# Third context-projection buffer and a reshuffled scratch layout in the gated cross-attention front end

A Trainium2 kernel in raw Bass, reviewed for correctness before it was run.

## The reference

~~~python
import numpy as np
import jax
import jax.numpy as jnp
def _softmax(x, axis=-1):
    return jax.nn.softmax(x, axis=axis)
def _gelu(x):
    return jax.nn.gelu(x, approximate=True)
def _silu(x):
    return jax.nn.silu(x)
def _sigmoid(x):
    return jax.nn.sigmoid(x)
def _layernorm(x, axis=-1, eps=1e-05):
    m = jnp.mean(x, axis=axis, keepdims=True)
    v = jnp.var(x, axis=axis, keepdims=True)
    return (x - m) / jnp.sqrt(v + eps)
def _scatter_add(tgt, idx, src, axis=0):
    return tgt.at[idx].add(src)
def _segment_sum(src, seg, n):
    return jax.ops.segment_sum(src, seg, n)
kernel_name = 'mk_flamingo_gated_d1_seqx_r4_c33102'
def setup_inputs(seed: int=0):
    np.random.seed(seed)
    _w = jnp.asarray
    def _rec_inputs():
        import jax
        import jax.numpy as jnp
        _rk = jax.random.key(seed)
        x = 7.22e-05 + 1 * jax.random.normal(jax.random.fold_in(_rk, 1), (4, 1024, 256), jnp.float32)
        _lenS = 1024 - jax.random.randint(jax.random.fold_in(_rk, 7), (4,), 0, max(1, 1024 // 4) + 1, jnp.int32)
        _lenS2 = 154 - jax.random.randint(jax.random.fold_in(_rk, 8), (4,), 0, max(1, 154 // 4) + 1, jnp.int32)
        _ctx_1024P = jax.random.normal(jax.random.fold_in(_rk, 11), (4, 16, 256), jnp.float32)
        _ctx_1024c = jax.random.dirichlet(jax.random.fold_in(_rk, 511), 0.3 * jnp.ones((16,), jnp.float32), (4, 154))
        _ctx_1024t = jnp.einsum('bsk,bkd->bsd', _ctx_1024c, _ctx_1024P)
        _ctx_1024t = _ctx_1024t * jax.lax.rsqrt(jnp.mean(jnp.square(_ctx_1024t)) + 1e-12) * 0.953939
        ctx_1024 = -0.000514642 + 1.00011 * (_ctx_1024t + 0.3 * jax.random.normal(jax.random.fold_in(_rk, 611), (4, 154, 256), jnp.float32))
        _g = jax.random.normal(jax.random.fold_in(_rk, 9001), (2, 1), jnp.float32)
        _g = jnp.sign(_g) * jnp.maximum(jnp.abs(_g), 1.0) + (_g == 0) * 1.0
        g_xattn = _g[0]
        g_ffn = _g[1]
        return (x, ctx_1024, g_xattn, g_ffn)
    x, ctx_1024, g_xattn, g_ffn = _rec_inputs()
    def _L0_xattn_setup():
        import jax, jax.numpy as jnp
        import numpy as np
        B, L_ENC, L_DEC, D = (16, 128, 128, 256)
        key = jax.random.key(seed)
        k1, k2, k3, k4, k5, k6 = jax.random.split(key, 6)
        encoder_hc = jax.random.normal(k1, (B, L_ENC, D), dtype=jnp.float32)
        decoder_hq = jax.random.normal(k2, (B, L_DEC, D), dtype=jnp.float32)
        w_sim = jax.random.normal(k3, (3 * D,), dtype=jnp.float32) * 0.02
        b_sim = jax.random.normal(k4, (1,), dtype=jnp.float32) * 0.02
        W_qv = jax.random.normal(k5, (4 * D, D), dtype=jnp.float32) * 0.02
        b_qv = jax.random.normal(k6, (D,), dtype=jnp.float32) * 0.02
        return {'encoder_hc': encoder_hc, 'decoder_hq': decoder_hq, 'w_sim': w_sim, 'b_sim': b_sim, 'W_qv': W_qv, 'b_qv': b_qv}
    _L0_xattn_all = _L0_xattn_setup()
    _L0_xattn_in = {k: v for k, v in _L0_xattn_all.items() if k in ('w_sim', 'b_sim', 'W_qv', 'b_qv')}
    del _L0_xattn_all
    def _L0_ffn_setup():
        import jax, jax.numpy as jnp
        import numpy as np
        BLOCK = 32
        W_BITS = 4
        ACT_BITS = 16
        def act_qdq(x):
            qmax = 2.0 ** (ACT_BITS - 1) - 1.0
            scale = jnp.maximum(jnp.max(jnp.abs(x)) / qmax, 1e-12)
            return jnp.clip(jnp.round(x / scale), -qmax - 1.0, qmax) * scale
        def fixed_qdq_u16(x):
            scale = 1.0 / 65536.0
            return jnp.clip(jnp.round(x / scale), 0.0, 65535.0) * scale
        def lpbq_dequant(w):
            O, I = w.shape
            qmax = 2.0 ** (W_BITS - 1) - 1.0
            wb = w.reshape(O, I // BLOCK, BLOCK)
            s = jnp.maximum(jnp.max(jnp.abs(wb), axis=-1, keepdims=True) / qmax, 1e-12)
            wq = jnp.clip(jnp.round(wb / s), -qmax - 1.0, qmax) * s
            return wq.reshape(O, I)
        key = jax.random.key(seed)
        k1, k2, k3, k4 = jax.random.split(key, 4)
        B, S, H, I = (2, 1024, 256, 768)
        x = jax.random.normal(k1, (B, S, H), jnp.float32)
        w_gate = jax.random.normal(k2, (I, H), jnp.float32) * 0.02
        w_up = jax.random.normal(k3, (I, H), jnp.float32) * 0.02
        w_down = jax.random.normal(k4, (H, I), jnp.float32) * 0.02
        return {'x': x, 'w_gate': w_gate, 'w_up': w_up, 'w_down': w_down}
    _L0_ffn_all = _L0_ffn_setup()
    _L0_ffn_in = {k: v for k, v in _L0_ffn_all.items() if k in ('w_gate', 'w_up', 'w_down')}
    del _L0_ffn_all
    return {'x': x, 'ctx_1024': ctx_1024, 'g_xattn': g_xattn, 'g_ffn': g_ffn, 'L0_xattn_w_sim': _L0_xattn_in['w_sim'], 'L0_xattn_b_sim': _L0_xattn_in['b_sim'], 'L0_xattn_W_qv': _L0_xattn_in['W_qv'], 'L0_xattn_b_qv': _L0_xattn_in['b_qv'], 'L0_ffn_w_gate': _L0_ffn_in['w_gate'], 'L0_ffn_w_up': _L0_ffn_in['w_up'], 'L0_ffn_w_down': _L0_ffn_in['w_down']}
def reference(x, ctx_1024, g_xattn, g_ffn, L0_xattn_w_sim, L0_xattn_b_sim, L0_xattn_W_qv, L0_xattn_b_qv, L0_ffn_w_gate, L0_ffn_w_up, L0_ffn_w_down):
    import jax
    import jax.numpy as jnp
    def _L0_xattn_ref(encoder_hc, decoder_hq, w_sim, b_sim, W_qv, b_qv):
        import jax, jax.numpy as jnp
        import numpy as np
        B, L_ENC, L_DEC, D = (16, 128, 128, 256)
        d = encoder_hc.shape[-1]
        w1, w2, w3 = (w_sim[:d], w_sim[d:2 * d], w_sim[2 * d:])
        Sim = (encoder_hc @ w1)[:, :, None] + (decoder_hq @ w2)[:, None, :] + jnp.einsum('bid,bjd->bij', encoder_hc * w3, decoder_hq) + b_sim[0]
        A = jax.nn.softmax(Sim, axis=2)
        hq_hat = jnp.einsum('bij,bjd->bid', A, decoder_hq)
        Batt = jax.nn.softmax(jnp.max(Sim, axis=2), axis=1)
        hc_bar = jnp.einsum('bi,bid->bd', Batt, encoder_hc)[:, None, :]
        hc_hat = jnp.broadcast_to(hc_bar, encoder_hc.shape)
        feats = jnp.concatenate([encoder_hc, hq_hat, encoder_hc * hq_hat, encoder_hc * hc_hat], axis=-1)
        hcq = feats @ W_qv + b_qv
        return hcq
    def _L0_ffn_ref(x, w_gate, w_up, w_down):
        import jax, jax.numpy as jnp
        import numpy as np
        BLOCK = 32
        W_BITS = 4
        ACT_BITS = 16
        def act_qdq(x):
            qmax = 2.0 ** (ACT_BITS - 1) - 1.0
            scale = jnp.maximum(jnp.max(jnp.abs(x)) / qmax, 1e-12)
            return jnp.clip(jnp.round(x / scale), -qmax - 1.0, qmax) * scale
        def fixed_qdq_u16(x):
            scale = 1.0 / 65536.0
            return jnp.clip(jnp.round(x / scale), 0.0, 65535.0) * scale
        def lpbq_dequant(w):
            O, I = w.shape
            qmax = 2.0 ** (W_BITS - 1) - 1.0
            wb = w.reshape(O, I // BLOCK, BLOCK)
            s = jnp.maximum(jnp.max(jnp.abs(wb), axis=-1, keepdims=True) / qmax, 1e-12)
            wq = jnp.clip(jnp.round(wb / s), -qmax - 1.0, qmax) * s
            return wq.reshape(O, I)
        x = act_qdq(x)
        up = act_qdq(x @ lpbq_dequant(w_up).T)
        gate = act_qdq(x @ lpbq_dequant(w_gate).T)
        sig = fixed_qdq_u16(jax.nn.sigmoid(gate))
        gate = act_qdq(gate * sig)
        o = act_qdq(gate * up)
        return o @ lpbq_dequant(w_down).T
    x = x + jnp.tanh(g_xattn[0]) * _L0_xattn_ref(_layernorm(x, axis=-1), ctx_1024, L0_xattn_w_sim, L0_xattn_b_sim, L0_xattn_W_qv, L0_xattn_b_qv)
    x = x + jnp.tanh(g_ffn[0]) * _L0_ffn_ref(_layernorm(x, axis=-1), L0_ffn_w_gate, L0_ffn_w_up, L0_ffn_w_down)
    return x
_drawn_inputs = setup_inputs
def setup_inputs(seed=0):
    import zlib
    import numpy as np
    out = dict(_drawn_inputs(seed))
    spreads = {}
    factors = {'L0_xattn_b_qv': 3.707}
    for name, (base, spread) in spreads.items():
        noise = np.random.default_rng([zlib.crc32(name.encode()), seed]).standard_normal(out[name].shape)
        drawn = base * np.exp(spread * noise) if base else spread * noise
        out[name] = jnp.asarray(drawn.astype(out[name].dtype))
    for name, factor in factors.items():
        out[name] = (out[name] * factor).astype(out[name].dtype)
    return out
~~~

## The kernel before

This version deadlocked:

~~~text
DeadlockException: Deadlock detected!
simulate(): machine quiescent with 29 timeline(s) still parked — deadlock:
  core 0 I-115: parked on SemWait { wait: SyncWait { sync_type: semaphore, id: 155, ant_name: Some("hq_ps"), wait_mode: sem_ge_imm, wait_value: Some(8), wait_reg: None }, receive_overhead_ns: 0 }
  core 0 I-1989: parked on SemWait { wait: SyncWait { sync_type: semaphore, id: 166, ant_name: Some("f_ps"), wait_mode: sem_ge_imm, wait_value: Some(4), wait_reg: None }, receive_overhead_ns: 8 }
  core 0 I-1991: parked on DeviceAcquire { device: Engine { engine: Activation, component: WAIT_STAGE }, role: OTHER, parts: DeviceParts { mask: 65535, mode: 0 } }
  core 0 I-2655: parked on SemWait { wait: SyncWait { sync_type: semaphore, id: 166, ant_name: Some("f_ps"), wait_mode: sem_ge_imm, wait_value: Some(3), wait_reg: None }, receive_overhead_ns: 7 }
  core 0 I-2657: parked on DeviceAcquire { device: Engine { engine: DVE, component: WAIT_STAGE }, role: OTHER, parts: DeviceParts { mask: 65535, mode: 0 } }
  core 0 I-2658: parked on DeviceAcquire { device: Engine { engine: DVE, component: WAIT_STAGE }, role: OTHER, parts: DeviceParts { mask: 65535, mode: 0 } }
  core 0 I-265: parked on SemWait { wait: SyncWait { sync_type: semaphore, id: 170, ant_name: Some("vp2_done"), wait_mode: sem_ge_imm, wait_value: Some(3), wait_reg: None }, receive_overhead_ns: 35 }
[cut]
~~~

Parts that the change does not touch are left out, as marked.

~~~python
from contextlib import ExitStack
import concourse.bass as bass
from concourse import mybir
from concourse.alu_op_type import AluOpType as ALU
F32 = mybir.dt.float32
F32R = mybir.dt.float32r
F16 = mybir.dt.float16
BF16 = mybir.dt.bfloat16
I16 = mybir.dt.int16
U16 = mybir.dt.uint16
I32 = mybir.dt.int32
ACT = mybir.ActivationFunctionType
AX = mybir.AxisListType
RMAX = bass.bass_isa.ReduceOp.max
ds = bass.ds
P = 128
B, S, D = 4, 1024, 256
J = 154
JP = J // 2
FF = 768
KD = D // P
KF = FF // P
TOK = B * S
TB = S // P
NP = TB // 2
PT = 2 * P
HALF = TOK // 2
NU = 2 * KF
CH = 512
NC = TOK // CH
CD = 256
ND = TOK // CD
SLOTS = 4
QB = 32
NB = FF * D // P // QB
WE = FF * D // P
QMAX = 32767.0
EPS = 1e-12
LN_EPS = 1e-5
COLS = 320
W_SCALE = 2.0 ** 11
def build(nc, x, ctx, g_xattn, g_ffn, w_sim, b_sim, w_qv, b_qv, w_gate, w_up, w_down, out):
    x1_dram = nc.dram_tensor("x1_scratch", (TOK, D), F32, kind="Internal").ap()
# ... lines 44 to 52 left out
        for k in shape[1:]:
            n *= k
        at = where[0]
        where[0] += -(-n // 32) * 32
        assert where[0] <= where[1], (name, where)
        return nc.alloc_sbuf_tensor_at(name, shape, dt, offset=at)
    r_hid = region(KF * TOK * 4)
    r_sgn = region(KF * TOK * 2)
    r_x = region(2 * KD * TOK * 2)
    r_wg = region(2 * KD * FF * 2)
    r_wu = region(2 * KD * FF * 2)
    r_wd = region(2 * KF * D * 2)
    r_tmp = region(12288)
    r_own = region(512 + 1280)
    def copy_of(r):
        return [r[0], r[1]]
    ident = place(r_own, "ident", [P, P], F32)
    cols = place(r_own, "cols", [P, COLS], F32)
    used = [0]
    def col(n=1):
        used[0] += n
        assert used[0] <= COLS
        return cols[:, used[0] - n:used[0]]
    hid = place(copy_of(r_hid), "hid", [P, KF, TOK], F32)
    gq = place(copy_of(r_sgn), "gq", [P, KF, TOK], I16)
    a = copy_of(r_x)
    xh = place(a, "xh", [P, KD, TOK], F16)
    xl = place(a, "xl", [P, KD, TOK], F16)
    a = copy_of(r_wg)
    wgh = place(a, "wgh", [P, KD, FF], F16)
    wgl = place(a, "wgl", [P, KD, FF], F16)
    a = copy_of(r_wu)
    wuh = place(a, "wuh", [P, KD, FF], F16)
    wul = place(a, "wul", [P, KD, FF], F16)
    a = copy_of(r_wd)
    wdh = place(a, "wdh", [P, KF, D], F16)
    wdl = place(a, "wdl", [P, KF, D], F16)
    a = copy_of(r_tmp)
    ag = place(a, "ag", [P, 2, HALF], I16)
    sq = place(a, "sq", [P, HALF], U16)
    a = copy_of(r_tmp)
    au = place(a, "au", [P, 2, HALF], I16)
    pq = [place(a, "pq0", [P, HALF], I16), place(copy_of(r_wg), "pq1", [P, HALF], I16)]
    oq = place(copy_of(r_tmp), "oq", [P, 2, KF, CD], I16)
    a = copy_of(r_x)
    oh = place(a, "oh", [P, 2, KF, CD], F16)
    ol = place(a, "ol", [P, 2, KF, CD], F16)
    xo = place([r_wg[0], r_wu[1]], "xo", [P, SLOTS, CD // P, D], F32)
    a = copy_of(r_sgn)
    yT = place(a, "yT", [P, KD, TOK], F32)
    xqi = place(a, "xqi", [P, 2, KD, CH], I16)
    wv = place(a, "wv", [P, 4 * KD, D], F32)
    we = place(a, "we", [P, 2, KD, D], F32)
    a = copy_of(r_hid)
    xa = place(a, "xa", [P, B * TB, D], F32)
    hT = place(a, "hT", [P, 2, KD, S], F32)
    aT = place(a, "aT", [JP, 2, 2, S], F32)
    prT = place(a, "prT", [P, 2, KD, S], F32)
    h = place(a, "h", [P, 2, TB, D], F32)
    a = copy_of(r_x)
    wr = place(a, "wr", [P, 3, WE], F32)
    wqi = place(a, "wqi", [P, WE], I16)
    wsc = place(a, "wsc", [P, NB], F32)
    wri = place(a, "wri", [P, NB], F32)
    cx = place(a, "cx", [JP, 2, 2, D], F32)
    cw = place(a, "cw", [JP, 2, 2, D], F32)
    cxT = place(a, "cxT", [P, KD, J], F32)
    a = copy_of(r_wd)
    cbi = place(a, "cbi", [P, 2, J], F32)
    row = place(a, "row", [1, D + 3], F32)
    diag = place(a, "diag", [P, P], F32)
    wcol = place(a, "wcol", [P, 3 * KD], F32)
    a = copy_of(r_tmp)
    yb = place(a, "yb", [P, 2, 2, D], F32)
    sc = place(a, "sc", [P, 3, 2, J], F32)
    cp = place(a, "cp", [P, 2, KD, J], F32)
    w2b = place(a, "w2b", [P, KD, P], F32)
    ones = place(a, "ones", [P, P], F32)
    st = place(a, "st", [P, 2, 6], F32)
    mv = col(4 * TB).rearrange("p (b t s) -> p b t s", b=2, s=2)
    vp, rstd, nmr = col(2 * TB), col(2 * TB), col(2 * TB)
    mhalf = col(TB)
    mv2 = col(4).rearrange("p (t s) -> p t s", s=2)
    vp2, rstd2 = col(2), col(2)
    nm, rs, ri = col(2 * TB), col(2 * TB), col(2 * TB)
    eb = col(TB)
    ymx = col(B * NP)
    gmx, umx, pmx, omx = col(NU), col(NU), col(NU), col(NU)
    c_m1, c_ngm, c_es, c_rs, c_hc = col(), col(), col(), col(), col(KD)
    c_t2 = col(2)
    c_tx, c_tf = c_t2[:, 0:1], c_t2[:, 1:2]
    c_bs = col()
    c_sm, c_sa, c_pw, c_wt, c_dn = col(), col(), col(), col(), col(3)
    c_loc, c_all = col(5), col(5)
    c_sx, c_ix, c_kg, c_kgq, c_ku, c_kuq = (col() for _ in range(6))
    c_sg, c_rg, c_cg, c_kp, c_kpq = (col() for _ in range(5))
    c_su, c_ru, c_cu, c_sp, c_rp, c_cp = (col() for _ in range(6))
    c_ko, c_so, c_ro, c_co, c_ft, c_fin = (col() for _ in range(6))
    ps = [nc.alloc_psum_tensor(f"ps{i}", [P, 4, 512], F32) for i in range(2)]
    hT_bank, s_bank, a_bank, y_bank = (ps[0][:, i, :] for i in range(4))
    m_bank, hq_bank = ps[1][:, 0, :], ps[1][:, 1, :]
    f_bank = [ps[1][:, 2, :], ps[1][:, 3, :]]
    x_v = x.rearrange("b (t p) d -> p (b t) d", p=P)
    ctx_v = ctx.rearrange("b (k p) d -> b p k d", p=JP)
    wqv_v = w_qv.rearrange("(k p) n -> p k n", p=P)
    wsim_v = w_sim.rearrange("(k p) -> p k", p=P)
    x1_v = x1_dram.rearrange("(t p) d -> p t d", p=P)
    out_v = out.rearrange("b (t p) d -> p (b t) d", p=P)
    with ExitStack() as stack:
        def sem(name):
            return stack.enter_context(nc.semaphore(name))
        x0_in = [sem(f"x0_in{i}") for i in range(NP)]
        xr_in = [sem(f"xr_in{i}") for i in range(1, B)]
        cx_in = [sem(f"cx_in{i}") for i in range(B)]
        small_in, wqv_in = sem("small_in"), sem("wqv_in")
        wffn_in = [sem(f"wffn_in{i}") for i in range(3)]
        x1_out = sem("x1_out")
        xo_in = [sem(f"xo_in{i}") for i in range(SLOTS)]
        out_out = [sem(f"out_out{i}") for i in range(SLOTS)]
        const_a, ident_rdy, mhalf_rdy, ones_rdy, rows_ps, tanh_rdy, bs_rdy, w2b_rdy = map(
            sem, ("const_a", "ident_rdy", "mhalf_rdy", "ones_rdy", "rows_ps", "tanh_rdy", "bs_rdy", "w2b_rdy"))
        bn_done, mv_done, vp_done, rstd_rdy, nmr_rdy, h_rdy = map(
            sem, ("bn_done", "mv_done", "vp_done", "rstd_rdy", "nmr_rdy", "h_rdy"))
        cxT_ps, cxT_rdy, cbi_ps, cbi_rdy, cp_rdy, cw_ps, cw_rdy = map(
            sem, ("cxT_ps", "cxT_rdy", "cbi_ps", "cbi_rdy", "cp_rdy", "cw_ps", "cw_rdy"))
        hT_ps, hT_rdy, sc_ps, nm_rdy, exp_rdy, ri_rdy, a_rdy = map(
            sem, ("hT_ps", "hT_rdy", "sc_ps", "nm_rdy", "exp_rdy", "ri_rdy", "a_rdy"))
        at_ps, aT_rdy, hq_ps, pr_rdy = map(sem, ("at_ps", "aT_rdy", "hq_ps", "pr_rdy"))
        m1_rdy, diag_rdy, m_ps, ngm_rdy, eb_rdy, hc_ps, crs_rdy, hc_rdy, we_rdy = map(
            sem, ("m1_rdy", "diag_rdy", "m_ps", "ngm_rdy", "eb_rdy", "hc_ps", "crs_rdy", "hc_rdy", "we_rdy"))
        f_ps, x1_rdy, bn2_done, mv2_done, vp2_done, rstd2_rdy, y_rdy, ym_done, yT_ps, yT_rdy = map(
            sem, ("f_ps", "x1_rdy", "bn2_done", "mv2_done", "vp2_done", "rstd2_rdy", "y_rdy", "ym_done", "yT_ps", "yT_rdy"))
        wchain, wall_rdy, wdiag_rdy, wm_ps, wri_rdy, wq_rdy, wqi_rdy, wqf_rdy, wn_rdy, wt_ps, wth_rdy, wt_rdy = map(
            sem, ("wchain", "wall_rdy", "wdiag_rdy", "wm_ps", "wri_rdy", "wq_rdy", "wqi_rdy", "wqf_rdy", "wn_rdy", "wt_ps", "wth_rdy", "wt_rdy"))
        ydiag_rdy, ym_ps = sem("ydiag_rdy"), sem("ym_ps")
# ... lines 188 to 200 left out
        LAG = 7
        N = B * NP
        W_AT = [10, 14, 18]
# ... lines 204 to 210 left out
        def place_of(n):
            return n // NP, n % NP, (n // NP) % 2
        def ge(eng, s, n):
            if not isinstance(n, int) or n > 0:
                eng.wait_ge(s, n)
# ... lines 216 to 218 left out
        def _(sp):
            for s in range(NP):
                sp.dma_start(xa[:, 2 * s:2 * s + 2, :], x_v[:, 2 * s:2 * s + 2, :]).then_inc(x0_in[s], 16)
                if s == 0:
# ... lines 223 to 232 left out
            for b in range(2, B):
                sp.wait_ge(hq_ps, (b - 2) * NP + NP)
                sp.dma_start(cx[:, b % 2], ctx_v[b]).then_inc(cx_in[b], 16)
            for b in range(B):
                sp.wait_ge(x1_rdy, b * NP + NP)
                sp.dma_start(x1_v[:, b * TB:(b + 1) * TB, :], xa[:, b * TB:(b + 1) * TB, :]).then_inc(x1_out, 16)
            sp.wait_ge(x1_out, 16 * B)
# ... lines 240 to 256 left out
        def _(pool):
# ... lines 258 to 280 left out
            pool.wait_ge(mhalf_rdy, 1)
            for s in range(NP):
                row_std(s, 0, 2 * s, 2 * s + 2)
            for m in range(N + LAG):
                if LAG <= m:
                    y_std(m - LAG)
                if m % NP == 2 and m // NP + 1 < B:
                    row_std(NP + m // NP, m // NP + 1, 0, TB)
                for i in range(3):
                    if m in (W_AT[i], W_AT[i] + 1):
# ... lines 291 to 297 left out
        def _(pe):
            def turn_context(b):
                pe.wait_ge(cx_in[b], 16)
                ge(pe, hc_rdy, b - 1)
                for k in range(2):
                    for d in range(KD):
                        tr = pe.transpose(m_bank[:, d * J + k * JP:d * J + (k + 1) * JP],
                                          cx[0:JP, b % 2, k, d * P:(d + 1) * P], ident[0:JP, 0:JP])
                tr.then_inc(cxT_ps, 1)
            def context_bias(b):
                pe.wait_ge(cxT_rdy, b + 1)
                for d in range(KD):
                    mm = pe.matmul(m_bank[:, 0:J], w2b[:, d, :], cxT[:, d, :], start=(d == 0), stop=(d == KD - 1))
                mm.then_inc(cbi_ps, 1)
            def context_w(b):
                pe.wait_ge(cbi_rdy, b + 1)
                pe.wait_ge(wqv_in, 16)
                for k in range(2):
                    o_ = m_bank[0:JP, k * D:(k + 1) * D]
                    for d in range(KD):
                        pe.matmul(o_, cxT[:, d, k * JP:(k + 1) * JP], wv[:, KD + d, :], start=(d == 0), stop=False)
                    mm = pe.matmul(o_, ones[0:1, 0:JP], row[0:1, 0:D], start=False, stop=True)
                mm.then_inc(cw_ps, 1)
            def turn_h(n):
                b, s, par = place_of(n)
                pe.wait_ge(h_rdy, n + 1)
                ge(pe, hT_rdy, n)
                for d in range(KD):
                    for t in range(2):
                        tr = pe.transpose(hT_bank[:, d * PT + t * P:d * PT + (t + 1) * P],
                                          h[:, par, 2 * s + t, d * P:(d + 1) * P], ident[:])
                tr.then_inc(hT_ps, 1)
            def score(n):
                b, s, par = place_of(n)
                pe.wait_ge(hT_rdy, n + 1)
                pe.wait_ge(cp_rdy, b + 1)
                ge(pe, nm_rdy, n)
                for t in range(2):
                    q = slice(s * PT + t * P, s * PT + (t + 1) * P)
                    for d in range(KD):
                        mm = pe.matmul(s_bank[:, t * J:(t + 1) * J], hT[:, par, d, q], cp[:, par, d, :],
                                       start=d == 0, stop=d == KD - 1)
                mm.then_inc(sc_ps, 1)
            def turn_a(n):
                pe.wait_ge(a_rdy, n + 1)
                ge(pe, aT_rdy, n)
                for k in range(2):
                    for t in range(2):
                        tr = pe.transpose(a_bank[0:JP, k * PT + t * P:k * PT + (t + 1) * P],
                                          sc[:, n % 3, t, k * JP:(k + 1) * JP], ident[:])
                tr.then_inc(at_ps, 1)
            def attend(n):
                b, s, par = place_of(n)
                pe.wait_ge(aT_rdy, n + 1)
                ge(pe, pr_rdy, n)
                q = slice(s * PT, (s + 1) * PT)
                for d in range(KD):
                    for k in range(2):
                        mm = pe.matmul(hq_bank[:, d * PT:(d + 1) * PT], cx[0:JP, par, k, d * P:(d + 1) * P],
                                       aT[0:JP, par, k, q], start=k == 0, stop=k == 1)
                mm.then_inc(hq_ps, 1)
            def project(n):
                b, s, par = place_of(n)
                pe.wait_ge(pr_rdy, n + 1)
                if s == 0:
                    pe.wait_ge(cw_rdy, b + 1)
                    pe.wait_ge(we_rdy, b + 1)
                ge(pe, x1_rdy, n - 1)
                for t in range(2):
                    q = slice(s * PT + t * P, s * PT + (t + 1) * P)
                    o_ = f_bank[n % 2][:, t * D:(t + 1) * D]
                    for k in range(2):
                        pe.matmul(o_, aT[0:JP, par, k, q], cw[0:JP, par, k, :], start=k == 0, stop=False)
                    for d in range(KD):
                        pe.matmul(o_, prT[:, par, d, q], wv[:, 2 * KD + d, :], start=False, stop=False)
                    for d in range(KD):
                        mm = pe.matmul(o_, hT[:, par, d, q], we[:, par, d, :], start=False, stop=d == KD - 1)
                mm.then_inc(f_ps, 1)
            def turn_y(n):
                pe.wait_ge(y_rdy, n + 1)
                ge(pe, yT_rdy, n)
                for d in range(KD):
                    for t in range(2):
                        tr = pe.transpose(y_bank[:, d * PT + t * P:d * PT + (t + 1) * P],
                                          yb[:, n % 2, t, d * P:(d + 1) * P], ident[:])
                tr.then_inc(yT_ps, 1)
            def batch_max(b):
                pe.wait_ge(diag_rdy, b + 1)
                pe.wait_ge(cw_rdy, min(b + 2, B))
                pe.matmul(m_bank[:, 0:P], ones[:], diag[:], start=True, stop=True).then_inc(m_ps, 1)
            def batch_sum(b):
                par = b % 2
                if NP * (b + 1) + 2 in W_AT:
                    pe.wait_ge(wall_rdy, W_AT.index(NP * (b + 1) + 2) + 1)
                pe.wait_ge(ngm_rdy, b + 1)
                pe.wait_ge(eb_rdy, b + 1)
                for d in range(KD):
                    for t in range(TB):
                        pe.matmul(m_bank[:, d:d + 1], h[:, par, t, d * P:(d + 1) * P], eb[:, t:t + 1],
                                  start=(t == 0), stop=(t == TB - 1))
                pe.matmul(m_bank[:, KD:KD + 1], ones[:], c_es, start=True, stop=True).then_inc(hc_ps, 1)
            def weight_max(m):
                pe.wait_ge(wdiag_rdy, m + 1)
                pe.wait_ge(ngm_rdy, W_AT[m] // NP)
                pe.matmul(m_bank[:, 0:P], ones[:], diag[:], start=True, stop=True).then_inc(wm_ps, 1)
            def turn_w(m):
                pe.wait_ge(wn_rdy, m + 1)
                if m == 0:
                    pe.wait_ge(hT_rdy, N)
                    pe.wait_ge(nm_rdy, N)
                    pe.wait_ge(aT_rdy, N)
                for q in range(3):
                    if m >= 1:
                        pe.wait_ge(wt_rdy, 3 * (m - 1) + q + 1)
                    for i in range(2):
                        for k in range(2):
                            at = (2 * q + i) * D + k * P if m < 2 else k * FF + (2 * q + i) * P
                            to = k * D + i * P if m < 2 else i * D + k * P
                            tr = pe.transpose(w_banks[q][:, to:to + P], wr[:, m, at:at + P], ident[:])
                    tr.then_inc(wt_ps, 1)
            pe.wait_ge(ident_rdy, 1)
            pe.wait_ge(ones_rdy, 1)
            pe.wait_ge(small_in, 16 * 5)
            pe.matmul(m_bank[:, 0:3], ones[0:1, :], row[0:1, D:D + 3], start=True, stop=True).then_inc(rows_ps, 1)
            pe.wait_ge(tanh_rdy, 1)
            pe.wait_ge(bs_rdy, 1)
            turn_context(0)
            pe.wait_ge(w2b_rdy, KD)
            context_bias(0)
            for m in range(N + LAG + 1):
                b, s = m // NP, m % NP
                if s == 1 and 1 <= b <= B:
                    batch_max(b - 1)
                if LAG <= m < N + LAG:
                    project(m - LAG)
                if m < N:
                    turn_h(m)
                if 1 <= m <= N:
# ... lines 436 to 456 left out
            pe.wait_ge(hc_rdy, B)
            pe.matmul(m_bank[:, 0:P], ones[:], diag[:], start=True, stop=True).then_inc(ym_ps, 1)
            def hidden(wh, wl, done, passed):
                with pe.Fori(0, KF) as k:
                    for hf in range(2):
                        pe.wait_ge(half_free[hf], k + 1 + done)
                        for q in range(4):
# ... lines 464 to 467 left out
                            for d in range(KD):
                                for w_ in (wh, wl):
                                    pe.matmul(ps[hf][:, q, :], w_[:, d, ds(k * P, P)], xh[:, d, n],
                                              start=d == 0 and w_ is wh, stop=False)
                            if passed == 0:
                                pe.wait_ge(xq_rdy, c + 1)
                            for d in range(KD):
                                mm = pe.matmul(ps[hf][:, q, :], wh[:, d, ds(k * P, P)], xl[:, d, n],
                                               start=False, stop=d == KD - 1)
                        mm.then_inc(unit_ps, 1)
            pe.wait_ge(wt_rdy, 9)
# ... lines 479 to 481 left out
            def down(c, par):
                pe.wait_ge(oh_rdy, c + 1)
                ge(pe, fin_rdy, c - 1)
                for low in (False, True):
                    if low:
                        pe.wait_ge(os_rdy, c + 1)
                    for t in range(CD // P):
                        q = slice(t * P, (t + 1) * P)
                        for k in range(KF):
                            for o_, w_ in ((ol, wdh),) if low else ((oh, wdh), (oh, wdl)):
                                mm = pe.matmul(ps[par][:, t, 0:D], o_[:, par, k, q], w_[:, k, :],
                                               start=not low and k == 0 and w_ is wdh, stop=low and k == KF - 1)
                mm.then_inc(dn_ps, 1)
# ... lines 495 to 498 left out
            with pe.Fori(1, ND // SLOTS) as g:
                for i in range(SLOTS):
                    down(g * SLOTS + i, i % 2)
        @block.scalar
        def _(act):
            act.dma_start(row[0:1, 0:D], b_qv.rearrange("(a n) -> a n", a=1)).then_inc(small_in, 16)
            for n, s in enumerate((g_xattn, g_ffn, b_sim)):
                act.dma_start(row[0:1, D + n:D + n + 1], s.rearrange("(a n) -> a n", a=1)).then_inc(small_in, 16)
            act.dma_start(wcol[:], wsim_v, allow_slow_non_contiguous=True).then_inc(small_in, 16)
            act.preload_act_table(ACT.Exp)
            act.wait_ge(rows_ps, 1)
            act.activation(c_t2, m_bank[:, 0:2], ACT.Tanh).then_inc(tanh_rdy, 1)
            def norm_x(n):
                b, s, par = place_of(n)
                act.wait_ge(nmr_rdy, n + 1 if b == 0 else NP + b)
                ge(act, hc_ps, b - 1)
                for t in range(2 * s, 2 * s + 2):
                    c = par * TB + t
                    a_ = act.activation(h[:, par, t, :], xa[:, b * TB + t, :], ACT.Identity,
                                        bias=nmr[:, c:c + 1], scale=rstd[:, c:c + 1])
                a_.then_inc(h_rdy, 1)
            def turned_h(n):
                b, s, par = place_of(n)
                act.wait_ge(hT_ps, n + 1)
                ge(act, f_ps, n - 2 * NP + 1)
                act.activation(hT[:, par, :, s * PT:(s + 1) * PT], hT_bank.rearrange("p (d n) -> p d n", d=KD),
                               ACT.Copy).then_inc(hT_rdy, 1)
            def exps(n):
                b, s, par = place_of(n)
                act.wait_ge(nm_rdy, n + 1)
                for t in range(2):
                    c = par * TB + 2 * s + t
                    a_ = act.activation(sc[:, n % 3, t, :], sc[:, n % 3, t, :], ACT.Exp, bias=nm[:, c:c + 1], scale=-1.0,
                                        accum_out=rs[:, c:c + 1])
                a_.then_inc(exp_rdy, 1)
            def normed(n):
                b, s, par = place_of(n)
                act.wait_ge(ri_rdy, n + 1)
                for t in range(2):
                    c = par * TB + 2 * s + t
                    a_ = act.activation(sc[:, n % 3, t, :], sc[:, n % 3, t, :], ACT.Copy, scale=ri[:, c:c + 1])
                a_.then_inc(a_rdy, 1)
            def turned_a(n):
                b, s, par = place_of(n)
                act.wait_ge(at_ps, n + 1)
                ge(act, f_ps, n - 2 * NP + 1)
                act.activation(aT[0:JP, par, :, s * PT:(s + 1) * PT],
                               a_bank[0:JP, :].rearrange("p (k n) -> p k n", k=2), ACT.Copy).then_inc(aT_rdy, 1)
            def turned_y(n):
                act.wait_ge(yT_ps, n + 1)
                act.activation(yT[:, :, n * PT:(n + 1) * PT], y_bank.rearrange("p (d n) -> p d n", d=KD),
                               ACT.Copy).then_inc(yT_rdy, 1)
            def turned_context(b):
                act.wait_ge(cxT_ps, b + 1)
                ge(act, cw_ps, b)
                act.activation(cxT[:], m_bank[:, 0:2 * J].rearrange("p (d j) -> p d j", d=KD), ACT.Copy).then_inc(cxT_rdy, 1)
            def context_k(b):
                act.wait_ge(cxT_rdy, b + 1)
                ge(act, sc_ps, NP * (b - 1))
                for d in range(KD):
                    a_ = act.activation(cp[:, b % 2, d, :], cxT[:, d, :], ACT.Identity, bias=wcol[:, d:d + 1],
                                        scale=wcol[:, 2 * KD + d:2 * KD + d + 1])
                a_.then_inc(cp_rdy, 1)
            def context_wv(b):
                act.wait_ge(cw_ps, b + 1)
                ge(act, f_ps, NP * (b - 1))
                act.activation(cw[0:JP, b % 2].rearrange("p k n -> p (k n)"), m_bank[0:JP, :], ACT.Copy).then_inc(cw_rdy, 1)
            def batch_exp(b):
                c = (b % 2) * TB
                act.wait_ge(ngm_rdy, b + 1)
                ge(act, hc_ps, b)
                act.activation(eb, nm[:, c:c + TB], ACT.Exp, bias=c_ngm, scale=-1.0, accum_out=c_es).then_inc(eb_rdy, 1)
            def weight_f(m):
                act.wait_ge(wqi_rdy, m + 1)
                act.activation(wr[:, m, :], wqi[:], ACT.Copy).then_inc(wqf_rdy, 1)
            def turned_w(m):
                for q in range(3):
                    act.wait_ge(wt_ps, 3 * m + q + 1)
                    act.activation(w_part(m, q, 0), w_seen(m, q), ACT.Copy).then_inc(wth_rdy, 1)
            act.wait_ge(small_in, 16 * 5)
            turned_context(0)
            context_k(0)
            norm_x(0)
            for m in range(N + LAG + 1):
                b, s = m // NP, m % NP
                if m < N:
                    turned_h(m)
                if m + 1 < N:
                    norm_x(m + 1)
                if s == 1 and 1 <= b <= B:
                    batch_exp(b - 1)
                if 2 <= m <= N + 1:
                    turned_a(m - 2)
                if 1 <= m <= N:
                    exps(m - 1)
                    normed(m - 1)
                if LAG < m:
                    turned_y(m - LAG - 1)
                if s == 3 and b + 1 < B:
                    turned_context(b + 1)
                    context_k(b + 1)
                if m == 1:
                    context_wv(0)
                if s == 0 and 1 <= b < B:
                    context_wv(b)
                if m - 2 in W_AT:
                    weight_f(W_AT.index(m - 2))
                if N + 3 <= m < N + 6:
                    turned_w(m - N - 3)
            act.wait_ge(scales, 1)
            for c in range(NC):
                ge(act, xq_rdy, c - 1)
                act.activation(xqi[:, c % 2], yT[:, :, c * CH:(c + 1) * CH], ACT.Copy, scale=c_ix).then_inc(xqi_rdy, 1)
            act.wait_ge(x1_out, 16 * B)
            with act.Fori(0, KF) as k:
                for hf in range(2):
                    act.wait_ge(unit_ps, k * 2 + hf + 1)
                    act.activation(unit(hid, k, hf), ps_half(hf), ACT.Copy).then_inc(half_free[hf], 1)
            act.preload_act_table(ACT.Sigmoid)
            act.wait_ge(scales, 2)
            def gate_int(k, hf):
                act.activation(unit(gq, k, hf), unit(hid, k, hf), ACT.Copy, scale=c_cg).then_inc(gq_rdy, 1)
            def gate_abs(k, hf):
                ge(act, p_rdy, k * 2 + hf - 1)
                plain(act)
                act.activation(ag[:, hf, :], unit(hid, k, hf), ACT.Abs, scale=c_cg).then_inc(ag_rdy, 1)
            def gate_sigmoid(k, hf):
                u = k * 2 + hf
                act.wait_ge(gq_rdy, u + 1)
                act.wait_ge(ag_rdy, u + 1)
                plain(act)
                act.activation(unit(hid, k, hf), unit(gq, k, hf), ACT.Sigmoid, scale=c_sg).then_inc(sig_rdy, 1)
            def up_steps(k, hf):
                u = k * 2 + hf
                ge(act, o_rdy, u - 1)
                act.activation(pq[hf][:], unit(hid, k, hf), ACT.Copy, scale=c_cp).then_inc(pq_rdy, 1)
                act.wait_ge(unit_ps, 2 * NU + u + 1)
                plain(act)
# ... lines 637 to 658 left out
            for u in range(2):
                act.activation(pq[u][:], hid[:, 0, u * HALF:(u + 1) * HALF], ACT.Copy, scale=c_cp).then_inc(pq_rdy, 1)
            with act.Fori(1, KF) as k:
                for hf in range(2):
                    up_steps(k, hf)
            act.wait_ge(scales, 5)
            def product_q(c, par):
                ge(act, os_rdy, c - 1)
                act.activation(oq[:, par], hid[:, :, ds(c * CD, CD)], ACT.Copy, scale=c_co).then_inc(oqa_rdy, 1)
            for i in range(SLOTS):
                product_q(i, i % 2)
# ... lines 670 to 673 left out
        def _(dve):
# ... lines 675 to 695 left out
            def context_bias(b):
                dve.wait_ge(cbi_ps, b + 1)
                dve.tensor_scalar(cbi[:, b % 2, :], m_bank[:, 0:J], c_bs, None, ALU.add).then_inc(cbi_rdy, 1)
            def scored(n):
                b, s, par = place_of(n)
                dve.wait_ge(sc_ps, n + 1)
                if s == 0:
                    dve.wait_ge(cbi_rdy, b + 1)
                ge(dve, at_ps, n - 2)
                for t in range(2):
                    c = par * TB + 2 * s + t
# ... lines 707 to 714 left out
            def attended(n):
# ... lines 716 to 718 left out
                dve.wait_ge(hT_rdy, n + 1)
                ge(dve, f_ps, n - 2 * NP + 1)
                dve.tensor_tensor(prT[:, par, :, q], hq_bank.rearrange("p (d n) -> p d n", d=KD), hT[:, par, :, q],
                                  ALU.mult).then_inc(pr_rdy, 1)
            def residual(n):
                g = 2 * n
                dve.wait_ge(f_ps, n + 1)
                x_ = xa[:, g:g + 2, :]
                dve.scalar_tensor_tensor(x_, f_bank[n % 2].rearrange("p (t d) -> p t d", t=2), c_tx, x_,
# ... lines 728 to 738 left out
            def norm_x1(n):
                dve.wait_ge(rstd2_rdy, n + 1)
                ge(dve, yT_ps, n - 1)
                for t in range(2):
                    i_ = dve.tensor_scalar(yb[:, n % 2, t, :], xa[:, 2 * n + t, :],
# ... lines 744 to 749 left out
            def batch_max(b):
                c = (b % 2) * TB
                dve.wait_ge(nm_rdy, b * NP + NP)
                dve.tensor_reduce(c_m1, nm[:, c:c + TB], AX.X, ALU.min).then_inc(m1_rdy, 1)
                dve.wait_ge(m1_rdy, b + 1)
                dve.tensor_scalar(diag[:], ident[:], c_m1, None, ALU.mult).then_inc(diag_rdy, 1)
            def batch_shift(b):
                dve.wait_ge(m_ps, b + 1)
                dve.tensor_reduce(c_ngm, m_bank[:, 0:P], AX.X, ALU.min).then_inc(ngm_rdy, 1)
            def summary(b):
                dve.wait_ge(hc_ps, b + 1)
                dve.reciprocal(c_rs, m_bank[:, KD:KD + 1]).then_inc(crs_rdy, 1)
                dve.wait_ge(crs_rdy, b + 1)
                dve.tensor_scalar(c_hc, m_bank[:, 0:KD], c_rs, None, ALU.mult).then_inc(hc_rdy, 1)
                dve.wait_ge(hc_rdy, b + 1)
                ge(dve, f_ps, NP * (b - 1))
                for d in range(KD):
                    i_ = dve.scalar_tensor_tensor(we[:, b % 2, d, :], wv[:, 3 * KD + d, :], c_hc[:, d:d + 1], wv[:, d, :],
                                                  ALU.mult, ALU.add)
                i_.then_inc(we_rdy, 1)
            WL = 6
# ... lines 771 to 781 left out
            def weight_unit(m):
                dve.wait_ge(wm_ps, m + 1)
                dve.tensor_reduce(c_sa, m_bank[:, 0:P], AX.X, ALU.max).then_inc(wall_rdy, 1)
                dve.wait_ge(wall_rdy, m + 1)
                wlink(m, 3, dve.tensor_scalar(c_pw.bitcast(I32), c_sa.bitcast(I32), 0x7F800000, None, ALU.bitwise_and))
# ... lines 787 to 801 left out
            dve.wait_ge(tanh_rdy, 1)
            dve.tensor_copy(c_bs, m_bank[:, 2:3]).then_inc(bs_rdy, 1)
            for s in range(NP):
                dve.wait_ge(x0_in[s], 16)
                stats(s, 0, 2 * s, 2 * s + 2)
# ... lines 807 to 812 left out
            for m in range(N + LAG):
                b, s = m // NP, m % NP
                more = b + 1 < B
                if LAG <= m:
# ... lines 817 to 835 left out
                if more and s < 3:
                    if s == 0:
                        dve.wait_ge(xr_in[b], 16)
                    stats(NP + b, b + 1, 3 * s, min(3 * s + 3, TB))
                if more and s == 2:
                    row_eps(NP + b, b + 1, 0, TB)
                    row_shift(NP + b, b + 1, 0, TB)
                if more and s == 3:
                    context_bias(b + 1)
# ... lines 845 to 860 left out
            dve.wait_ge(ym_ps, 1)
            link(dve.tensor_reduce(c_all[:, 0:1], m_bank[:, 0:P], AX.X, ALU.max))
            link(dve.tensor_scalar(c_sx, c_all[:, 0:1], 1.0 / QMAX, EPS, ALU.mult, ALU.max))
            dve.reciprocal(c_ix, c_sx).then_inc(scales, 1)
# ... lines 865 to 895 left out
            def gated(u):
                k, hf = u // 2, u % 2
                dve.wait_ge(sig_rdy, u + 1)
                ge(dve, p_rdy, u)
                dve.tensor_scalar(sq[:], hid[:, k, hf * HALF:(hf + 1) * HALF], 65536.0, None, ALU.mult).then_inc(sq_rdy, 1)
            def gated_max(u):
# ... lines 902 to 951 left out
            def signed(c, par):
# ... lines 953 to 957 left out
                dve.wait_ge(oqs_rdy, c + 1)
                ge(dve, dn_ps, c - 1)
                dve.tensor_copy(oh[:, par], oq[:, par]).then_inc(oh_rdy, 1)
                dve.wait_ge(oh_rdy, c + 1)
# ... lines 962 to 982 left out
_INS = ["x", "ctx_1024", "g_xattn", "g_ffn", "L0_xattn_w_sim", "L0_xattn_b_sim", "L0_xattn_W_qv", "L0_xattn_b_qv",
        "L0_ffn_w_gate", "L0_ffn_w_up", "L0_ffn_w_down"]
def kernel(**inputs):
    import numpy as _np
    import concourse.bacc as _bacc
    from concourse.bass_utils import run_bass_kernel_spmd as _run
    nc = _bacc.Bacc("TRN2", target_bir_lowering=False, num_devices=1)
    arrays, args = {}, []
    for name in _INS:
        v = _np.ascontiguousarray(inputs[name])
        arrays[f"in_{name}"] = v
        args.append(nc.dram_tensor(f"in_{name}", v.shape, mybir.dt.from_np(v.dtype), kind="ExternalInput").ap())
    out = nc.dram_tensor("out_dram", (B, S, D), F32, kind="ExternalOutput").ap()
# ... lines 996 to 999 left out
~~~

## The change

The pipelined front end stalled because the Scalar engine waited for old projections before it could store the next batch's context projection. Giving `cw` three slots indexed by `b % 3` relaxes that wait by one batch, so `context_wv(2)` no longer waits for `project(3)`. To make room in the activation region, `cxT` moves into the down-weight region, whose scratch contents are meant to be dead before the down weights arrive.

~~~diff
--- before.py
+++ after.py
@@ -114,12 +114,12 @@
     wqi = place(a, "wqi", [P, WE], I16)
     wsc = place(a, "wsc", [P, NB], F32)
     wri = place(a, "wri", [P, NB], F32)
     cx = place(a, "cx", [JP, 2, 2, D], F32)
-    cw = place(a, "cw", [JP, 2, 2, D], F32)
-    cxT = place(a, "cxT", [P, KD, J], F32)
+    cw = place(a, "cw", [JP, 3, 2, D], F32)
     a = copy_of(r_wd)
     cbi = place(a, "cbi", [P, 2, J], F32)
+    cxT = place(a, "cxT", [P, KD, J], F32)
     row = place(a, "row", [1, D + 3], F32)
     diag = place(a, "diag", [P, P], F32)
     wcol = place(a, "wcol", [P, 3 * KD], F32)
     a = copy_of(r_tmp)
@@ -366,9 +366,9 @@
                 for t in range(2):
                     q = slice(s * PT + t * P, s * PT + (t + 1) * P)
                     o_ = f_bank[n % 2][:, t * D:(t + 1) * D]
                     for k in range(2):
-                        pe.matmul(o_, aT[0:JP, par, k, q], cw[0:JP, par, k, :], start=k == 0, stop=False)
+                        pe.matmul(o_, aT[0:JP, par, k, q], cw[0:JP, b % 3, k, :], start=k == 0, stop=False)
                     for d in range(KD):
                         pe.matmul(o_, prT[:, par, d, q], wv[:, 2 * KD + d, :], start=False, stop=False)
                     for d in range(KD):
                         mm = pe.matmul(o_, hT[:, par, d, q], we[:, par, d, :], start=False, stop=d == KD - 1)
@@ -560,10 +560,10 @@
                                         scale=wcol[:, 2 * KD + d:2 * KD + d + 1])
                 a_.then_inc(cp_rdy, 1)
             def context_wv(b):
                 act.wait_ge(cw_ps, b + 1)
-                ge(act, f_ps, NP * (b - 1))
-                act.activation(cw[0:JP, b % 2].rearrange("p k n -> p (k n)"), m_bank[0:JP, :], ACT.Copy).then_inc(cw_rdy, 1)
+                ge(act, f_ps, NP * (b - 2))
+                act.activation(cw[0:JP, b % 3].rearrange("p k n -> p (k n)"), m_bank[0:JP, :], ACT.Copy).then_inc(cw_rdy, 1)
             def batch_exp(b):
                 c = (b % 2) * TB
                 act.wait_ge(ngm_rdy, b + 1)
                 ge(act, hc_ps, b)
~~~

## The check

The check is the build for the chip, then a run in the instruction-level simulator with its race detector on. The run must end, and the outputs must be finite and agree with the reference within bounds. The ways it can end:

A. it passes
B. a data race: two accesses to the same memory (SBUF, PSUM or DRAM) that nothing orders, a PSUM bank conflict among them
C. a semaphore race: a wait that different increments can meet, or an increment or clear that is not ordered with a wait and can change what the wait sees
D. deadlock or hang: instructions wait on each other for ever, whether the build finds the cycle, the simulator stops, or the run times out
E. NaN or inf turns up in an output or on the way
F. wrong values: finite, but they differ from the reference by more than the check allows
G. a read of memory that was never written or still holds another tile's data, or an access out of bounds
H. the build refuses the kernel: no space, an operand or instruction that the hardware rules do not allow, or a check of the builder such as low-precision accumulation
I. the chip stops the program with an error

## The review, before the run

**The old cycle.** NP = 4, N = 16, LAG = 7.
- Before, `context_wv(2)` (Scalar, m = 8) needed f_ps >= 4, which is `project(3)` on PE at m = 10.
- PE at m = 9 first runs `batch_max(1)`, with `pe.wait_ge(cw_rdy, min(b + 2, B))` = 3. That closed the cycle.
- Now `ge(act, f_ps, NP * (b - 2))` is 0 for b = 2. For b = 3 it is 4 at m = 12, and PE issues `project(3)` at m = 10. `batch_max(2)` at m = 13 then gets cw_rdy 4. This cycle is gone.

**cw slots.** b = 0..3 use slots 0, 1, 2, 0. Slot 0 is rewritten only after f_ps >= 4, so all four projections of batch 0 have read it. The reader uses `b % 3` too and waits `cw_rdy, b + 1`. Safe.

**Space.**
- r_x is 32768 bytes: wr 18432, wqi 3072, wsc and wri 384, cx 4096, cw 6144, total 32128. Fits.
- r_wd is 6144 bytes: cbi 0–1248, cxT 1248–2496, row 2496–3552, diag 3552–4064, wcol 4064–4096. Fits.

**cxT lifetime.** `turned_context` waits `cw_ps, b`, so the previous batch's PE reads are done. The Scalar engine's own `context_k` reads are covered by its wait on `cxT_ps`, which PE signals after `score` has waited for `cp_rdy`. The last PE read is `context_w(3)`, covered by cw_ps 4, long before wdh is written. Safe.

**Other waits.** `summary(2)` needs f_ps 4 and `summary(3)` needs 8, each issued several trips earlier. `turned_h(8)` needs f_ps 1, from PE m = 7. `turn_context(3)` needs hc_rdy 2, from the m = 10 summary. The weight steps at m = 10, 14 and 18 share `m_bank` and `diag`. Their Vector order is not shown, and the previous run stopped before them, so some deadlock risk remains.

**xl over cw.** xl covers 16384–32768 of r_x. It is written after `scales` 1, when every projection has finished. Safe.

**Least trust: `diag` against the down weights.** wdh and wdl share r_wd: wdh is 0–3072, wdl is 3072–6144.
- The Scalar engine runs `turned_w(2)` at m = 21, writing the high part and signalling wth_rdy. The low part also reads PSUM; by the Trainium skill's PSUM page GpSimd cannot, so it is almost certainly on Vector, which signals wt_rdy.
- `turn_w(2)` must precede the last `turn_y` on PE. Otherwise the Scalar engine blocks at m = 21 and `turned_y(14)` never comes. The Vector low part most likely sits in the same trips.
- `diag` is still needed afterwards. PE ends the front end with `pe.matmul(m_bank[:, 0:P], ones[:], diag[:], start=True, stop=True).then_inc(ym_ps, 1)`.
- That diagonal carries the maximum of all 16 y tiles, and the last follows `project(15)` at m = 22. So `diag` is rewritten after the down weights have been stored.

The old layout put `diag` at 2304–2816, inside wdh. The new one puts it at 3552–4064, inside the first third of wdl. Nothing shown rewrites wdl later, and `pe.wait_ge(wt_rdy, 9)` only confirms the earlier write. If Vector does both writes, with a wait or an explicit drain between them that covers the first, no race is reported.

`down` then multiplies oh by wdl. Elements 240–495 of wdl in each partition hold fp32 bits: zeros, plus one value on the diagonal. That value's low 16 bits are close to random. About 1 in 32 such fp16 patterns has an all-ones exponent, so over 128 partitions the chance that none is NaN or inf is (31/32)^128, about 2%. Whole output columns would become NaN or inf. If every pattern were finite, the error would still be far too large.

The escape is a low-part step for the down weights placed after Vector's `dve.wait_ge(ym_ps, 1)`. The hidden lines could allow it, but the Scalar timing argues against it.

**Numerics and PSUM otherwise.** The groups sharing a bank run one after another, and start flags sit on each first matmul. No new dtype or shape is involved. Safe.

A 0.17, B 0.08, C 0.02, D 0.17, E 0.43, F 0.10, G 0.01, H 0.01, I 0.01

Forecast: E

## The result

The version read memory that it had not written, or went out of bounds.

~~~text
RuntimeError: Attempt to read data for sbuf tensor wdl_60 (id: 17) accessed memory that's potentially conflicting with
  - diag_88 (line 58, 
~~~

## The repair

A later version passed the same check. Against the failing version:

~~~diff
--- before.py
+++ after.py
@@ -114,25 +114,25 @@
     wqi = place(a, "wqi", [P, WE], I16)
     wsc = place(a, "wsc", [P, NB], F32)
     wri = place(a, "wri", [P, NB], F32)
     cx = place(a, "cx", [JP, 2, 2, D], F32)
     cw = place(a, "cw", [JP, 3, 2, D], F32)
     a = copy_of(r_wd)
     cbi = place(a, "cbi", [P, 2, J], F32)
     cxT = place(a, "cxT", [P, KD, J], F32)
     row = place(a, "row", [1, D + 3], F32)
-    diag = place(a, "diag", [P, P], F32)
+    w2b = place(a, "w2b", [P, KD, P], F32)
     wcol = place(a, "wcol", [P, 3 * KD], F32)
     a = copy_of(r_tmp)
     yb = place(a, "yb", [P, 2, 2, D], F32)
     sc = place(a, "sc", [P, 3, 2, J], F32)
     cp = place(a, "cp", [P, 2, KD, J], F32)
-    w2b = place(a, "w2b", [P, KD, P], F32)
+    diag = place(a, "diag", [P, P], F32)
     ones = place(a, "ones", [P, P], F32)
     st = place(a, "st", [P, 2, 6], F32)
     mv = col(4 * TB).rearrange("p (b t s) -> p b t s", b=2, s=2)
     vp, rstd, nmr = col(2 * TB), col(2 * TB), col(2 * TB)
     mhalf = col(TB)
     mv2 = col(4).rearrange("p (t s) -> p t s", s=2)
     vp2, rstd2 = col(2), col(2)
     nm, rs, ri = col(2 * TB), col(2 * TB), col(2 * TB)
     eb = col(TB)
~~~

## Why

**What the message says.** A read through `wdl` found bytes that the simulator counts as belonging to `diag`. Both are separate tensors carved from the same region, `r_wd`, by `copy_of(r_wd)`.

**The offsets, in bytes per partition.** `wdh` takes KF × D × 2 = 3072 bytes, so it covers 0–3072 and `wdl` covers 3072–6144. The scratch copy of the region, padded to 32 bytes, runs as follows:
- `cbi` covers 0–1248 and `cxT` covers 1248–2496.
- `row` covers 2496–3552, `diag` covers 3552–4064, and `wcol` covers 4064–4096.

So `diag` lies on elements 240–495 of `wdl`. The first slice, `wdl[:, 0, :]`, spans 3072–3584 and already reaches 32 bytes into it. In any call of `down`, the second matmul of the t = 0, k = 0 step, the one with `(oh, wdl)`, touches bytes of `diag`. `down` is the only reader of `wdl` in the printed code.

**The order of events.** The Scalar engine calls `turned_w(m - N - 3)` for the down weights at m = 21, inside the front-end loop. After its own loop, PE still executes `pe.matmul(m_bank[:, 0:P], ones[:], diag[:], start=True, stop=True).then_inc(ym_ps, 1)`. That matmul needs `diag` filled with the maxima of the normalised tiles, and the last of these follows `project(15)`, issued at m = 22. Taken with the message, this means that `diag` is written again after the low part of the down weights has been stored over the same bytes. The final owner of those bytes is `diag`, and the simulator refuses the later read through `wdl`.

**Relation to the change.** The change did not create the overlap. Without `cxT` in the region, `diag` stood at 2304–2816, inside `wdh`. That version deadlocked first: PE's `batch_max(1)` at m = 9 waits for cw_rdy 3, ahead of `project(3)` at m = 10, while `context_wv(2)` on the Scalar engine waited for that projection. The third `cw` slot let the run go on to the down projection. Moving `cxT` shifted `diag` by 1248 bytes, into `wdl`.

**The repair.** Placing `diag` after `cp` in `r_tmp` removes the fault. It now covers 10272–10784 there, under `sq` and `pq0`, whose printed writes come after the y maximum: `gated` waits for `sig_rdy`, which follows `scales` 2, and `scales` 1 already comes after `dve.wait_ge(ym_ps, 1)`. The bytes of `wdl` are no longer written by anything that outlives the weight preparation. This cures the corruption; it does not merely quiet the checker.

Moving `w2b` into `r_wd` makes the room. Keeping both in `r_tmp` would need 12384 bytes against 12288, and the assert in `place` would fire. `w2b` is safe in `r_wd` because its printed reader, `context_bias`, has run for the last time before the down weights are stored.

The repaired layout also settles two points. `w2b` covers 3552–4576, all of the old `diag` range, and the version passes. So overlap alone is not refused, and `wdl` does get written over that whole range. `wcol` also stays under `wdl` and does no harm.

**Not settled.** The lines that write `wdl` and that refill `diag` for the y maximum are left out, and the message is cut before it names an instruction. The exact trip of each write, and which `diag` write came last, are inferred from the printed reader of `diag` and from the repair.

## On a chip

Yes: by the code, the down projection would multiply by fp32 bits of `diag` read as fp16 low-part weights, giving wrong or non-finite outputs with no error raised by the overlap itself. This rests on the code's offsets and on the order of writes inferred above; nothing was run on a chip.

## The review in hindsight

The review named the cause exactly: "So `diag` is rewritten after the down weights have been stored", with `diag` at 3552–4064 inside `wdl`. It reached this by laying out `r_wd` and following `diag` to its last reader, the `ym_ps` matmul. It then chose E and gave G one percent.

The statement "Elements 240–495 of wdl in each partition hold fp32 bits" is right; the step that went wrong is the conclusion drawn from the count of NaN patterns, "Whole output columns would become NaN or inf". It assumed that the simulator would hand those bytes to the matmul. `place` makes `diag` and `wdl` two separate tensors at overlapping offsets. A read through one of bytes last written through the other is a read of another tile's data, which the simulator refuses at the read, before any product can become NaN. Having noted how a race report could be ruled out, the review did not ask whether the read itself would be refused.

## What to carry to other kernels

When a region is shared by address between scratch and later data, list for every scratch tensor its last write and last read, and compare them with the first write of what lies over it; a scratch tensor that is refilled for a late reduction is the one to look for. When a tensor is inserted into such a region, recompute every offset behind it. Overlap by itself passed here in the repaired version; what failed was a refill after the new owner had been written. In this simulator the fault showed here as a refused read, ahead of any wrong value or NaN.
